# A change to a kernel

A Trainium2 kernel in raw Bass. Each change is traced through the code before it is run; then its result is given, and at the end why.

## The inputs

From the reference program:

~~~python
kernel_name = 'mk_dlrm_tower_d1_rec_r8_1eb9c9'
~~~

The reference program's inputs, by name, type and shape:

~~~text
dense_ctx: float32 [1024, 16]
ids: int32 [1024, 39]
tbl_0: float32 [125000, 16]
tbl_1: float32 [1000, 16]
tbl_2: float32 [1000, 16]
tbl_3: float32 [125000, 16]
tbl_4: float32 [1000, 16]
tbl_5: float32 [125000, 16]
tbl_6: float32 [12500, 16]
tbl_7: float32 [1250, 16]
tbl_8: float32 [1250, 16]
tbl_9: float32 [125000, 16]
tbl_10: float32 [1000, 16]
tbl_11: float32 [1000, 16]
tbl_12: float32 [12500, 16]
tbl_13: float32 [12500, 16]
tbl_14: float32 [12500, 16]
tbl_15: float32 [1000, 16]
tbl_16: float32 [1250, 16]
tbl_17: float32 [125000, 16]
tbl_18: float32 [1000, 16]
tbl_19: float32 [1000, 16]
tbl_20: float32 [125000, 16]
tbl_21: float32 [1000, 16]
tbl_22: float32 [125000, 16]
tbl_23: float32 [1000, 16]
tbl_24: float32 [125000, 16]
tbl_25: float32 [125000, 16]
tbl_26: float32 [12500, 16]
tbl_27: float32 [1000, 16]
tbl_28: float32 [1000, 16]
tbl_29: float32 [125000, 16]
tbl_30: float32 [1000, 16]
tbl_31: float32 [12500, 16]
tbl_32: float32 [1250, 16]
tbl_33: float32 [12500, 16]
tbl_34: float32 [125000, 16]
tbl_35: float32 [12500, 16]
tbl_36: float32 [12500, 16]
tbl_37: float32 [125000, 16]
tbl_38: float32 [125000, 16]
W_top1: float32 [272, 512]
b_top1: float32 [512]
W_top2: float32 [512, 256]
b_top2: float32 [256]
W_top3: float32 [256, 1]
L0_rec_w0: float32 [39, 39, 128]
L0_rec_w1: float32 [39, 64, 128]
L0_rec_w2: float32 [39, 64, 128]
L0_rec_b0: float32 [128]
L0_rec_b1: float32 [128]
L0_rec_b2: float32 [128]
~~~

## The kernel

This version passes the check below.

~~~python
import concourse.bass as bass
from concourse import mybir
FP32 = mybir.dt.float32
FP32R = mybir.dt.float32r
I32 = mybir.dt.int32
ALU = mybir.AluOpType
ACT = mybir.ActivationFunctionType
AX = mybir.AxisListType
B, F, D, S = 1024, 39, 16, 128
HALF = S // 2
CHUNK = 128
CHUNKS = B // CHUNK
QS = 4
SB = CHUNK // QS
N = SB * D
STEPS = CHUNKS * QS
SHIFTS = (F + 1) // 2
SLOTS = S // F
ROWS0 = SLOTS * F
TILES0 = -(-SHIFTS // SLOTS)
LAST0 = (SHIFTS - SLOTS * (TILES0 - 1)) * F
TILES = (F + 1) // 2
LASTT = (F - 2 * (TILES - 1)) * HALF
GT = 2
GROUPS = [(a, a + GT) for a in (*range(0, TILES - 2 * GT, GT), TILES - GT, TILES - 2 * GT)]
NG = len(GROUPS)
TAIL = NG - 2
SPLIT = {1: (0, 1, 2, 3, 6, TAIL), 2: (4, 5, 6, TAIL)}
TWICE = {1: (0, 2, 4, 6), 2: (2, 4, 6)}
POOL_GROUPS = [(0, 4), (4, TILES0)]
G_FIRST = NG
G_STEP = 2 * NG
K_FIRST = len(SPLIT[1])
K_STEP = K_FIRST + len(SPLIT[2])
GATHERS = (26, F)
PAIRS_CUT = 8
RELUS_AFTER = {1: 0, 0: 0, 2: 6}
SUM2_AT = 8
SUM01_AT = 6
RING = 8
HRING = 4
J1, J2, DENSE = 512, 256, 16
MN = 512
def rows_of(layer, tile):
    if layer == 0:
        return LAST0 if tile == TILES0 - 1 else ROWS0
    return LASTT if tile == TILES - 1 else S
def is_split(layer, t):
    if layer == 0:
        return False
    g = next(g for g, (a, b) in enumerate(GROUPS) if a <= t < b)
    return g in SPLIT[layer] and (g != TAIL or t == TILES - 1)
def tile_at(layer, t):
    before = [(l, x) for l in range(3) for x in range(TILES if l else TILES0)]
    before = before[:before.index((layer, t))]
    return sum(is_split(*x) == is_split(layer, t) for x in before)
def build(nc, dense, ids, tables, wa, wb, w1, w2, biases, wt1, bt1, wt2, bt2, wt3, ident, out):
    def sb(name, shape, dt=FP32):
        return nc.alloc_sbuf_tensor(name, shape, dt)
    sem = nc.alloc_semaphore
    x0_dram = nc.dram_tensor("x0_scratch", [STEPS, 2 * F, N], FP32).ap()
    ids_all = sb("ids_all", [CHUNK, CHUNKS, F], I32)
    ids_now = sb("ids_now", [CHUNK, F], I32)
    emb = sb("emb", [CHUNK, F * D])
    x0t = sb("x0t", [F, QS, D, SB])
    eye = sb("eye", [128, 128])
    x0_rep = sb("x0_rep", [ROWS0, N])
    x0_shift = sb("x0_shift", [ROWS0, TILES0, N])
    x0_pair = sb("x0_pair", [S, 2, TILES, N])
    direct01 = sb("direct01", [S, 2, N])
    direct2 = sb("direct2", [S, N])
    logit01 = sb("logit01", [S, B])
    logit2 = sb("logit2", [S, B])
    prod_ptr = nc.sbuf_base
    prod = sb("prod", [S, RING, GT, N])
    low = nc.alloc_sbuf_tensor_at("low", [S, RING, GT, N], FP32R, offset=prod_ptr)
    high = sb("high", [S, HRING, GT, N], FP32R)
    kinds = [is_split(l, t) for l in range(3) for t in range(TILES if l else TILES0)]
    n32, nsp = kinds.count(False), kinds.count(True)
    w_32 = sb("w_32", [S, n32, S])
    w_hi = sb("w_hi", [S, nsp, S], FP32R)
    w_lo = sb("w_lo", [S, nsp, S], FP32R)
    bias = sb("bias", [S, 3])
    bias_t1 = sb("bias_t1", [128, J1 // 128])
    bias_t2 = sb("bias_t2", [128, J2 // 128])
    w_t3 = sb("w_t3", [128, J2 // 128])
    stage = prod[:, :, :, :].rearrange("p r g n -> p (r g n)").rearrange("p (t s) -> p t s", s=S)
    STAGE = {0: 0, 1: 2 * TILES0, 2: 2 * TILES0 + TILES}
    even = x0_pair[:, 0, :, :].rearrange("p t n -> p (t n)")
    odd = x0_pair[:, 1, :, :].rearrange("p t n -> p (t n)")
    w_t1 = even[:, 0:3 * J1].rearrange("p (k j) -> p k j", k=3)
    w_t2 = even[:, 3 * J1:3 * J1 + 4 * J2].rearrange("p (k j) -> p k j", k=4)
    dense_t = even[0:DENSE, 3 * J1 + 4 * J2:3 * J1 + 4 * J2 + B]
    y_row = even[0:1, 3 * J1 + 4 * J2 + B:3 * J1 + 4 * J2 + 2 * B]
    dense_in = even[:, 3 * J1 + 4 * J2 + 2 * B:3 * J1 + 4 * J2 + 2 * B + CHUNKS * DENSE].rearrange(
        "p (c f) -> p c f", f=DENSE)
    h1 = odd[:, 0:4 * B].rearrange("p (m b) -> p m b", m=4)
    h2 = odd[:, 4 * B:6 * B].rearrange("p (m b) -> p m b", m=2)
    z_ps = {l: nc.alloc_psum_tensor(f"z{l}_ps", [S, N], FP32) for l in range(3)}
    tr_ps = [nc.alloc_psum_tensor(f"tr{i}_ps", [S, N], FP32) for i in range(2)]
    x_dup = {l: nc.alloc_psum_tensor(f"x{l}_dup", [S, N], FP32) for l in (1, 2)}
    mlp_ps = list(z_ps.values())
    MR = len(mlp_ps)
    s_ids, s_idsc, s_eye, s_dense = sem("ids_loaded"), sem("ids_copied"), sem("eye_loaded"), sem("dense_loaded")
    s_w, s_bias, s_wz = sem("weights_loaded"), sem("biases_loaded"), sem("weights_zeroed")
    s_xz = sem("x0_pads_zeroed")
    s_ws, s_wp = sem("weights_summed"), sem("weights_ready")
    s_emb = sem("emb_gathered")
    s_tr, s_trc, s_scr = sem("transposed"), sem("transposes_copied"), sem("x0_stored")
    s_shift = sem("shifts_loaded")
    s_pair = [[sem(f"pairs_loaded_{p}_{part}") for part in "ab"] for p in ("even", "odd")]
    s_prod0, s_used0 = sem("layer0_products_ready"), sem("layer0_products_used")
    s_prod, s_used = sem("products_ready"), sem("products_used")
    s_hi, s_lo = sem("high_ready"), sem("low_ready")
    s_z = {l: sem(f"z{l}_ready") for l in range(3)}
    s_x = {1: sem("x1_ready"), 2: sem("x2_ready")}
    s_d = {l: sem(f"direct{l}_ready") for l in range(3)}
    s_sum01, s_sum2 = sem("direct01_summed"), sem("direct2_summed")
    s_wt = sem("mlp_weights_loaded")
    s_dtr, s_dtc = sem("dense_transposed"), sem("dense_copied")
    s_m, s_mr = sem("mlp_product_ready"), sem("mlp_relu_done")
    s_out = sem("y_stored")
    s_pe_note, s_pool_note = sem("transposes_begun"), sem("gathers_begun")
    def layers_of(c, q):
        if c is None:
            return (0, 1)
        return (2,) if q == QS - 1 and isinstance(c, int) and c == CHUNKS - 1 else (0, 2, 1)
    def start_of(c, q, layer):
        if c is None:
            return 0, 0
        g, k = G_FIRST + G_STEP * q + G_STEP * QS * c, K_FIRST + K_STEP * q + K_STEP * QS * c
        return (g, k) if layer in (0, 2) else (g + NG, k + len(SPLIT[2]))
    def step_of(c, q, layer):
        return 0 if c is None else QS * c + (q + (0 if layer == 2 else 1))
    def parity_of(c, q, layer):
        return 0 if c is None else (q + (0 if layer == 2 else 1)) % 2
    def slot_of(c, q, layer):
        last = isinstance(c, int) and c == CHUNKS - 1 and layers_of(c, q) == (2,)
        if c is None or last:
            return start_of(c, q, layer)
        return start_of(0, q, layer)
    block = nc.Block()
    with block:
        @block.sync
        def _(sp):
            sp.dma_start(ids_all[:, :, :], ids.rearrange("(c p) f -> p c f", p=CHUNK)).then_inc(s_ids, 16)
            sp.dma_start(eye[:, :], ident).then_inc(s_eye, 16)
            sp.wait_ge(s_wz, 1)
            full = ROWS0 * (TILES0 - 1)
            sp.dma_start(stage[0:ROWS0, 0:TILES0 - 1, :],
                         wa[0:full, :].rearrange("(t p) s -> p t s", p=ROWS0)).then_inc(s_w, 16)
            sp.dma_start(stage[0:LAST0, TILES0 - 1, :], wa[full:full + LAST0, :]).then_inc(s_w, 16)
            sp.dma_start(stage[F:ROWS0, TILES0, :], wb[F:ROWS0, :]).then_inc(s_w, 16)
            sp.dma_start(stage[0:ROWS0, TILES0 + 1:2 * TILES0 - 1, :],
                         wb[ROWS0:full, :].rearrange("(t p) s -> p t s", p=ROWS0)).then_inc(s_w, 16)
            sp.dma_start(stage[0:LAST0, 2 * TILES0 - 1, :], wb[full:full + LAST0, :]).then_inc(s_w, 16)
            for l, w in ((1, w1), (2, w2)):
                flat = w.rearrange("h k s -> (h k) s")
                n = S * (TILES - 1)
                sp.dma_start(stage[:, STAGE[l]:STAGE[l] + TILES - 1, :],
                             flat[0:n, :].rearrange("(t p) s -> p t s", p=S)).then_inc(s_w, 16)
                sp.dma_start(stage[0:LASTT, STAGE[l] + TILES - 1, :], flat[n:n + LASTT, :]).then_inc(s_w, 16)
            def row(i, r):
                return x0_dram[i, r, :]
            def load_shifts(i):
                for j in range(SLOTS):
                    tiles = len(range(j, SHIFTS, SLOTS))
                    at = row(i, j)
                    sp.dma_start(x0_shift[j * F:(j + 1) * F, 0:tiles, :],
                                 bass.AP(at.tensor, at.offset, [[N, F], [SLOTS * N, tiles], [1, N]])).then_inc(s_shift, 16)
                    sp.dma_start(x0_rep[j * F:(j + 1) * F, :], x0_dram[i, 0:F, :]).then_inc(s_shift, 16)
            def load_pairs(i, parity):
                for part, (t0, t1) in enumerate(((0, PAIRS_CUT), (PAIRS_CUT, TILES))):
                    for j in range(2):
                        tiles = len(range(2 * t0 + j, min(2 * t1, F), 2))
                        at = row(i, 2 * t0 + j)
                        sp.dma_start(x0_pair[j * HALF:(j + 1) * HALF, parity, t0:t0 + tiles, :],
                                     bass.AP(at.tensor, at.offset, [[0, HALF], [2 * N, tiles], [1, N]])
                                     ).then_inc(s_pair[parity][part], 16)
            def chunk(c):
                sp.wait_ge(s_scr, 32 * (c + 1))
                for q in range(QS):
                    i = QS * c + q
                    if not (isinstance(c, int) and i == 0):
                        sp.wait_ge(s_used0, i)
                    load_shifts(i)
                    if not (isinstance(c, int) and i < 2):
                        sp.wait_ge(s_prod, G_STEP * i + (G_FIRST + NG - 2 * G_STEP))
                    load_pairs(i, q % 2)
            sp.wait_ge(s_xz, 1)
            chunk(0)
            with sp.Fori(1, CHUNKS) as c:
                chunk(c)
            sp.wait_ge(s_prod, start_of(CHUNKS - 1, QS - 2, 1)[0])
            sp.dma_start(dense_in, dense.rearrange("(c p) f -> p c f", p=CHUNK)).then_inc(s_dense, 16)
            sp.dma_start(w_t1[:, 0:2, :], wt1[0:2 * S, :].rearrange("(k p) j -> p k j", p=S)).then_inc(s_wt, 16)
            sp.dma_start(w_t1[0:DENSE, 2, :], wt1[2 * S:2 * S + DENSE, :]).then_inc(s_wt, 16)
            sp.dma_start(w_t2, wt2.rearrange("(k p) j -> p k j", p=128)).then_inc(s_wt, 16)
            sp.wait_ge(s_mr, 2 * 4 + 2 * 2 + 2)
            sp.dma_start(out.rearrange("b o -> o b"), y_row[:, :]).then_inc(s_out, 16)
            sp.wait_ge(s_out, 16)
        @block.gpsimd
        def _(pool):
            pool.wait_ge(s_ids, 16)
            def indices(c):
                nc.gpsimd.tensor_copy(ids_now[:, :], ids_all[:, c, :]).then_inc(s_idsc, 1)
                pool.wait_ge(s_idsc, c + 1)
                pool.sem_inc(s_pool_note, 1)
            def gather(f0, f1):
                for f in range(f0, f1):
                    pool.indirect_dma_start(emb[:, f * D:(f + 1) * D], None, tables[f][:, :],
                                            bass.IndirectOffsetOnAxis(ap=ids_now[:, f:f + 1], axis=0)).then_inc(s_emb, 16)
            def store(c):
                pool.wait_ge(s_trc, QS * (c + 1))
                for half in range(2):
                    dst = x0_dram[bass.ds(QS * c, QS), half * F:(half + 1) * F, :]
                    pool.dma_start(dst.rearrange("q f n -> f q n"),
                                   x0t[:, :, :, :].rearrange("f q d b -> f q (d b)")).then_inc(s_scr, 16)
            def products0(step):
                pool.wait_ge(s_shift, 2 * SLOTS * 16 * (step + 1))
                for a, b in POOL_GROUPS:
                    nc.gpsimd.tensor_tensor(x0_shift[:, a:b, :], x0_shift[:, a:b, :],
                                            x0_rep[:, :].unsqueeze(1).to_broadcast([ROWS0, b - a, N]),
                                            ALU.mult).then_inc(s_prod0, 1)
            indices(0)
            gather(0, F)
            store(0)
            products0(0)
            with pool.Fori(0, CHUNKS - 1) as c:
                products0(QS * c + 1)
                pool.wait_ge(s_tr, QS * (c + 1))
                pool.wait_ge(s_emb, 16 * F * (c + 1))
                indices(c + 1)
                gather(0, GATHERS[0])
                products0(QS * c + 2)
                gather(GATHERS[0], GATHERS[1])
                products0(QS * c + 3)
                store(c + 1)
                products0(QS * c + 4)
            for q in range(1, QS):
                products0(QS * (CHUNKS - 1) + q)
        @block.tensor
        def _(pe):
            def transposes(c):
                pe.wait_ge(s_emb, 16 * F * (c + 1))
                rows = emb[:, :].rearrange("b (f d) -> b d f", d=D)
                for r in range(4):
                    if not (isinstance(c, int) and c == 0 and r < 2):
                        pe.wait_ge(s_trc, 4 * c + r - 1)
                    pe.sem_inc(s_pe_note, 1)
                    for d in range(4):
                        last = nc.tensor.transpose(tr_ps[r % 2][0:F, d * CHUNK:(d + 1) * CHUNK],
                                                   rows[:, 4 * r + d, :], eye[:, :])
                    last.then_inc(s_tr, 1)
            def layer(l, c, q, step):
                g0, k0 = start_of(c, q, l)
                sg, sk = slot_of(c, q, l)
                if not (isinstance(step, int) and step == 0):
                    pe.wait_ge(s_d[l], step)
                if l == 0:
                    for g, (a, b) in enumerate(POOL_GROUPS):
                        pe.wait_ge(s_prod0, len(POOL_GROUPS) * step + g + 1)
                        for t in range(a, b):
                            n = rows_of(l, t)
                            last = nc.tensor.matmul(z_ps[l][:, :], w_32[0:n, tile_at(l, t), :], x0_shift[0:n, t, :],
                                                    start=(t == 0), stop=(t == TILES0 - 1))
                    last.then_inc(s_used0, 1)
                    return
                k = 0
                left = sum((3 if rows_of(l, t) > HALF else 2) if is_split(l, t) else 1
                           for t in range(TILES))
                first = [True]
                def product(w, p):
                    nonlocal left
                    left -= 1
                    last = nc.tensor.matmul(z_ps[l][:, :], w, p, start=first[0], stop=(left == 0))
                    first[0] = False
                    return last
                for g, (a, b) in enumerate(GROUPS):
                    slot = (sg + g) % RING
                    if g in SPLIT[l]:
                        hslot = (sk + k) % HRING
                        if g == TAIL:
                            pe.wait_ge(s_prod, g0 + g + 1)
                            for t in range(a, b - 1):
                                product(w_32[0:rows_of(l, t), tile_at(l, t), :], prod[0:rows_of(l, t), slot, t - a, :])
                            at = tile_at(l, b - 1)
                            pe.wait_ge(s_hi, k0 + k + 1)
                            product(w_lo[0:LASTT, at, :], high[0:LASTT, hslot, 0, :])
                            pe.wait_ge(s_lo, k0 + k + 1)
                            last = product(w_hi[:, at, :], high[:, hslot, 0, :])
                        else:
                            pe.wait_ge(s_hi, k0 + k + 1)
                            for t in range(a, b):
                                n, at = rows_of(l, t), tile_at(l, t)
                                product(w_hi[0:n, at, :], high[0:n, hslot, t - a, :])
                                product(w_lo[0:n, at, :], high[0:n, hslot, t - a, :])
                            pe.wait_ge(s_lo, k0 + k + 1)
                            for t in range(a, b):
                                n, at = rows_of(l, t), tile_at(l, t)
                                last = product(w_hi[0:n, at, :], low[0:n, slot, t - a, :])
                        k += 1
                    else:
                        pe.wait_ge(s_prod, g0 + g + 1)
                        for t in range(a, b):
                            n, at = rows_of(l, t), tile_at(l, t)
                            last = product(w_32[0:n, at, :], prod[0:n, slot, t - a, :])
                    last.then_inc(s_used, 1)
            pe.wait_ge(s_eye, 16)
            transposes(0)
            pe.wait_ge(s_wp, 1)
            layer(0, None, 0, 0)
            layer(1, None, 0, 0)
            def body(c, q):
                for l in layers_of(c, q):
                    layer(l, c, q, step_of(c, q, l))
                    if l == 0 and q == 1 and not (isinstance(c, int) and c == CHUNKS - 1):
                        transposes(c + 1)
            with pe.Fori(0, CHUNKS - 1) as c:
                for q in range(QS):
                    body(c, q)
            for q in range(QS):
                body(CHUNKS - 1, q)
            pe.wait_ge(s_dense, 16)
            for r in range(2):
                for j in range(4):
                    last = nc.tensor.transpose(tr_ps[r][0:DENSE, j * CHUNK:(j + 1) * CHUNK],
                                               dense_in[:, 4 * r + j, :], eye[:, :])
                last.then_inc(s_dtr, 1)
            pe.wait_ge(s_wt, 48)
            pe.wait_ge(s_d[2], STEPS)
            pe.wait_ge(s_dtc, 2)
            pe.wait_ge(s_sum01, STEPS + 2)
            pe.wait_ge(s_sum2, STEPS)
            n = 0
            for nb in range(B // MN):
                cols = slice(nb * MN, (nb + 1) * MN)
                for m in range(J1 // 128):
                    if n >= MR:
                        pe.wait_ge(s_mr, n - MR + 1)
                    ps = mlp_ps[n % MR]
                    js = slice(m * 128, (m + 1) * 128)
                    nc.tensor.matmul(ps[:, :], w_t1[:, 0, js], logit01[:, cols], start=True, stop=False)
                    nc.tensor.matmul(ps[:, :], w_t1[:, 1, js], logit2[:, cols], start=False, stop=False)
                    nc.tensor.matmul(ps[:, :], w_t1[0:DENSE, 2, js], dense_t[:, cols],
                                     start=False, stop=True).then_inc(s_m, 1)
                    n += 1
            for nb in range(B // MN):
                cols = slice(nb * MN, (nb + 1) * MN)
                pe.wait_ge(s_mr, 4 * (nb + 1))
                for m in range(J2 // 128):
                    pe.wait_ge(s_mr, n - MR + 1)
                    js = slice(m * 128, (m + 1) * 128)
                    for k in range(4):
                        last = nc.tensor.matmul(mlp_ps[n % MR][:, :], w_t2[:, k, js], h1[:, k, cols],
                                                start=(k == 0), stop=(k == 3))
                    last.then_inc(s_m, 1)
                    n += 1
            for nb in range(B // MN):
                cols = slice(nb * MN, (nb + 1) * MN)
                pe.wait_ge(s_mr, 8 + 2 * (nb + 1))
                pe.wait_ge(s_mr, n - MR + 1)
                for k in range(2):
                    last = nc.tensor.matmul(mlp_ps[n % MR][0:1, :], w_t3[:, k:k + 1], h2[:, k, cols],
                                            start=(k == 0), stop=(k == 1))
                last.then_inc(s_m, 1)
                n += 1
        @block.scalar
        def _(act):
            with nc.allow_non_contiguous_dma("one column of biases"):
                for l in range(3):
                    act.dma_start(bias[:, l:l + 1], biases[l].unsqueeze(1)).then_inc(s_bias, 16)
                act.dma_start(bias_t1[:, :], bt1.rearrange("(m p) -> p m", p=128)).then_inc(s_bias, 16)
                act.dma_start(bias_t2[:, :], bt2.rearrange("(m p) -> p m", p=128)).then_inc(s_bias, 16)
                act.dma_start(w_t3[:, :], wt3.rearrange("(m p) o -> p (m o)", p=128)).then_inc(s_bias, 16)
            def copy_transposes(c):
                if not (isinstance(c, int) and c == 0):
                    act.wait_ge(s_scr, 32 * c)
                for r in range(4):
                    act.wait_ge(s_tr, 4 * c + r + 1)
                    nc.scalar.copy(x0t[:, :, 4 * r:4 * r + 4, :],
                                   tr_ps[r % 2][0:F, :].rearrange("f (d q b) -> f q d b", d=4, q=QS)).then_inc(s_trc, 1)
            def round_high(l, g, c, q):
                g0, k0 = start_of(c, q, l)
                sg, sk = slot_of(c, q, l)
                k = SPLIT[l].index(g)
                a, b = GROUPS[g]
                n = S
                act.wait_ge(s_prod, g0 + g + 1)
                if not (c is None and sk + k < HRING):
                    act.wait_ge(s_used, g0 + g - groups_back(c, q, l, g, HRING) + 1)
                if g == TAIL:
                    nc.scalar.copy(high[0:LASTT, (sk + k) % HRING, 0, :],
                                   prod[0:LASTT, (sg + g) % RING, b - 1 - a, :]).then_inc(s_hi, 1)
                else:
                    nc.scalar.copy(high[0:n, (sk + k) % HRING, 0:b - a, :],
                                   prod[0:n, (sg + g) % RING, 0:b - a, :]).then_inc(s_hi, 1)
            def groups_back(c, q, l, g, back):
                order = [(y, x) for y in (() if c is None else (2, 1)) + layers_of(c, q) if y for x in range(NG)]
                here = at = max(n for n, x in enumerate(order) if x == (l, g))
                while back:
                    at -= 1
                    back -= order[at][1] in SPLIT[order[at][0]]
                return here - at
            def relus(l, groups, step, parity):
                if l == 0:
                    act.wait_ge(s_used0, step + 1)
                else:
                    act.wait_ge(s_used, groups)
                first = isinstance(step, int) and step == 0
                if l < 2:
                    if not first:
                        act.wait_ge(s_prod, G_STEP * step + (G_FIRST - G_STEP + (0 if l == 0 else NG)))
                    nc.scalar.activation(x_dup[l + 1][0:HALF, :], z_ps[l][0:HALF, :], ACT.Relu, bias=bias[0:HALF, l:l + 1])
                    nc.scalar.activation(x_dup[l + 1][HALF:S, :], z_ps[l][0:HALF, :], ACT.Relu,
                                         bias=bias[0:HALF, l:l + 1]).then_inc(s_x[l + 1], 1)
                    act.wait_ge(s_sum01, step + 1)
                    nc.scalar.activation(direct01[l * HALF:(l + 1) * HALF, parity, :], z_ps[l][HALF:S, :], ACT.Relu,
                                         bias=bias[HALF:S, l:l + 1]).then_inc(s_d[l], 1)
                else:
                    if not first:
                        act.wait_ge(s_sum2, step)
                    nc.scalar.activation(direct2[:, :], z_ps[l][:, :], ACT.Relu, bias=bias[:, l:l + 1]).then_inc(s_d[l], 1)
            def flow(layers, c, q, before):
                for l in layers:
                    for g in range(NG if l else 0):
                        if before and g == RELUS_AFTER[before[0]]:
                            relus(*before)
                            if before[0] == 0 and q == 1 and not (isinstance(c, int) and c == CHUNKS - 1):
                                copy_transposes(c + 1)
                            before = None
                        if g in SPLIT[l]:
                            round_high(l, g, c, q)
                    if before:
                        relus(*before)
                    before = (l, start_of(c, q, l)[0] + NG, step_of(c, q, l), parity_of(c, q, l))
            act.wait_ge(s_bias, 96)
            copy_transposes(0)
            flow((0, 1), None, 0, None)
            def body(c, q):
                flow(layers_of(c, q), c, q, (1, start_of(c, q, layers_of(c, q)[0])[0], QS * c + q, q % 2))
            with act.Fori(0, CHUNKS - 1) as c:
                for q in range(QS):
                    body(c, q)
            for q in range(QS):
                body(CHUNKS - 1, q)
            relus(2, start_of(CHUNKS - 1, QS - 1, 2)[0] + NG, STEPS - 1, (STEPS - 1) % 2)
            act.wait_ge(s_prod, start_of(CHUNKS - 1, QS - 2, 1)[0])
            for r in range(2):
                act.wait_ge(s_dtr, r + 1)
                nc.scalar.copy(dense_t[:, r * MN:(r + 1) * MN], tr_ps[r][0:DENSE, :]).then_inc(s_dtc, 1)
            n = 0
            for dst, b_col, m_tiles in ((h1, bias_t1, 4), (h2, bias_t2, 2)):
                for nb in range(B // MN):
                    for m in range(m_tiles):
                        act.wait_ge(s_m, n + 1)
                        nc.scalar.activation(dst[:, m, nb * MN:(nb + 1) * MN], mlp_ps[n % MR][:, :], ACT.Relu,
                                             bias=b_col[:, m:m + 1]).then_inc(s_mr, 1)
                        n += 1
            for nb in range(B // MN):
                act.wait_ge(s_m, n + 1)
                nc.scalar.copy(y_row[:, nb * MN:(nb + 1) * MN], mlp_ps[n % MR][0:1, :]).then_inc(s_mr, 1)
                n += 1
        @block.vector
        def _(dve):
            for t in (TILES0 - 1, TILES0, 2 * TILES0 - 1, STAGE[1] + TILES - 1):
                nc.vector.memset(stage[:, t, :], 0.0)
            nc.vector.memset(stage[:, STAGE[2] + TILES - 1, :], 0.0).then_inc(s_wz, 1)
            nc.vector.memset(x0_shift[:, TILES0 - 1, :], 0.0).then_inc(s_sum01, 2)
            nc.vector.memset(x0_pair[HALF:S, :, TILES - 1, :], 0.0).then_inc(s_xz, 1)
            dve.wait_ge(s_w, 9 * 16)
            nc.vector.tensor_tensor(stage[0:ROWS0, 0:TILES0, :], stage[0:ROWS0, 0:TILES0, :],
                                    stage[0:ROWS0, TILES0:2 * TILES0, :], ALU.add).then_inc(s_ws, 1)
            dve.wait_ge(s_ws, 1)
            def weights_of(split):
                for l in range(3):
                    n = ROWS0 if l == 0 else S
                    for t in range(TILES if l else TILES0):
                        if is_split(l, t) == split:
                            yield stage[0:n, STAGE[l] + t, :], (slice(0, n), tile_at(l, t))
            for raw, at in weights_of(False):
                nc.vector.tensor_copy(w_32[at], raw)
            for raw, at in weights_of(True):
                last = nc.vector.tensor_copy(w_hi[at], raw)
            last.then_inc(s_ws, 1)
            dve.wait_ge(s_ws, 2)
            for raw, at in weights_of(True):
                last = nc.vector.tensor_tensor(w_lo[at], raw, w_hi[at].bitcast(FP32), ALU.subtract)
            last.then_inc(s_ws, 1)
            dve.wait_ge(s_ws, 3)
            for l in (1, 2):
                at = tile_at(l, TILES - 1)
                last = nc.vector.tensor_copy(w_hi[HALF:S, at, :], w_hi[0:HALF, at, :])
            last.then_inc(s_wp, 1)
            dve.wait_ge(s_wp, 1)
            ring = prod[:, :, :, :].rearrange("p r g n -> p (r g) n")
            def products(l, g, groups, c, q, step, parity):
                g0, _ = start_of(c, q, l)
                sg, _ = slot_of(c, q, l)
                a, b = GROUPS[g][0], GROUPS[g + groups - 1][1]
                if not (c is None and g + groups <= RING):
                    dve.wait_ge(s_used, g0 + g + groups - RING)
                slot = (sg + g) % RING
                if g == 0:
                    dve.wait_ge(s_x[l], step + 1)
                for part, first_tile in enumerate((0, PAIRS_CUT)):
                    if l == 1 and a == first_tile:
                        dve.wait_ge(s_pair[parity][part], 16 * (step + 2 - parity))
                nc.vector.tensor_tensor(ring[:, slot * GT:slot * GT + b - a, :], x0_pair[:, parity, a:b, :],
                                        x_dup[l][:, :].unsqueeze(1).to_broadcast([S, b - a, N]),
                                        ALU.mult).then_inc(s_prod, groups)
            def low_parts(l, g, c, q):
                _, k0 = start_of(c, q, l)
                sg, sk = slot_of(c, q, l)
                k = SPLIT[l].index(g)
                a, b = GROUPS[g]
                n = S
                slot = (sg + g) % RING
                dve.wait_ge(s_hi, k0 + k + 1)
                if g == TAIL:
                    hs = (sk + k) % HRING
                    nc.vector.tensor_tensor(high[HALF:S, hs, 0, :], prod[0:LASTT, slot, b - 1 - a, :],
                                            high[0:LASTT, hs, 0, :].bitcast(FP32), ALU.subtract).then_inc(s_lo, 1)
                    return
                nc.vector.tensor_tensor(low[0:n, slot, 0:b - a, :], prod[0:n, slot, 0:b - a, :],
                                        high[0:n, (sk + k) % HRING, 0:b - a, :].bitcast(FP32), ALU.subtract).then_inc(s_lo, 1)
            def sum_direct(src, dst, step, ready, count):
                dve.wait_ge(ready, step + 1)
                nc.vector.tensor_reduce(dst[:, bass.ds(SB * step, SB)], src.rearrange("p (d b) -> p b d", d=D),
                                        AX.X, ALU.add).then_inc(count, 1)
            def flow(layers, c, q):
                due = []
                for l in layers:
                    if l == 0:
                        continue
                    step, parity = step_of(c, q, l), parity_of(c, q, l)
                    g = 0
                    while g < NG:
                        groups = 2 if g in TWICE[l] else 1
                        products(l, g, groups, c, q, step, parity)
                        for at in due:
                            low_parts(*at, c, q)
                        due = [(l, x) for x in range(g, g + groups) if x in SPLIT[l]]
                        g += groups
                        if l == 2 and g == SUM01_AT:
                            sum_direct(direct01[:, parity, :], logit01, step, s_d[1], s_sum01)
                        if l == 1 and g == SUM2_AT and c is not None:
                            sum_direct(direct2[:, :], logit2, step - 1, s_d[2], s_sum2)
            flow((0, 1), None, 0)
            def body(c, q):
                flow(layers_of(c, q), c, q)
            with dve.Fori(0, CHUNKS - 1) as c:
                for q in range(QS):
                    body(c, q)
            for q in range(QS):
                body(CHUNKS - 1, q)
            sum_direct(direct2[:, :], logit2, STEPS - 1, s_d[2], s_sum2)
def kernel(dense_ctx, ids, W_top1, b_top1, W_top2, b_top2, W_top3,
           L0_rec_w0, L0_rec_w1, L0_rec_w2, L0_rec_b0, L0_rec_b1, L0_rec_b2, **tables):
    import numpy as np
    import concourse.bacc as bacc
    from concourse.bass_utils import run_bass_kernel_spmd
    nc = bacc.Bacc("TRN2", target_bir_lowering=False, num_devices=1)
    arrays = {}
    def given(name, a):
        arrays[name] = np.ascontiguousarray(a)
        return nc.dram_tensor(name, arrays[name].shape, mybir.dt.from_np(arrays[name].dtype), kind="ExternalInput").ap()
    h = np.tile(np.arange(F), SHIFTS)
    k = (h + np.repeat(np.arange(SHIFTS), F)) % F
    w0 = np.asarray(L0_rec_w0)
    args = [given("dense_ctx", dense_ctx), given("ids", ids), [given(f"tbl_{f}", tables[f"tbl_{f}"]) for f in range(F)],
            given("w0_hk", w0[h, k]), given("w0_kh", w0[k, h]), given("w1", L0_rec_w1), given("w2", L0_rec_w2),
            [given("b0", L0_rec_b0), given("b1", L0_rec_b1), given("b2", L0_rec_b2)],
            given("w_top1", W_top1), given("b_top1", b_top1), given("w_top2", W_top2), given("b_top2", b_top2),
            given("w_top3", W_top3), given("identity", np.eye(128, dtype=np.float32))]
    out = nc.dram_tensor("y", (B, 1), FP32, kind="ExternalOutput").ap()
    build(nc, *args, out)
    r = run_bass_kernel_spmd(nc, [arrays], core_ids=[0])
    return r.results[0]["y"]
~~~

## The check

Each version is built for the chip and then run in the instruction-level simulator with its race detector on. The run must end, and the outputs must be finite and agree with the reference within bounds. A version can fail by a data race, a semaphore race, a deadlock, NaN or inf, wrong values, a read of memory that it has not written, or a refusal by the build. The simulator fills memory that was never written with NaN and refuses most reads of bytes that still belong to an earlier tile.

## Change 1, to the kernel above

~~~diff
--- before.py
+++ after.py
@@ -28,13 +28,15 @@
 SPLIT = {1: (0, 1, 2, 3, 6, TAIL), 2: (4, 5, 6, TAIL)}
 TWICE = {1: (0, 2, 4, 6), 2: (2, 4, 6)}
 POOL_GROUPS = [(0, 4), (4, TILES0)]
-G_FIRST = NG
+G_FIRST = 2 * NG
 G_STEP = 2 * NG
-K_FIRST = len(SPLIT[1])
-K_STEP = K_FIRST + len(SPLIT[2])
-GATHERS = (26, F)
-PAIRS_CUT = 8
-RELUS_AFTER = {1: 0, 0: 0, 2: 6}
+K_FIRST = 2 * len(SPLIT[1])
+K_STEP = len(SPLIT[1]) + len(SPLIT[2])
+GATHERS = 20
+PAIRS = (0, 6, 12, TILES)
+RELU0_AFTER = 5
+RELU2_AFTER = 6
+TR_AT = 1
 SUM2_AT = 8
 SUM01_AT = 6
 RING = 8
@@ -108,7 +110,7 @@
     s_emb = sem("emb_gathered")
     s_tr, s_trc, s_scr = sem("transposed"), sem("transposes_copied"), sem("x0_stored")
     s_shift = sem("shifts_loaded")
-    s_pair = [[sem(f"pairs_loaded_{p}_{part}") for part in "ab"] for p in ("even", "odd")]
+    s_pair = [[sem(f"pairs_loaded_{p}_{part}") for part in range(len(PAIRS) - 1)] for p in ("even", "odd")]
     s_prod0, s_used0 = sem("layer0_products_ready"), sem("layer0_products_used")
     s_prod, s_used = sem("products_ready"), sem("products_used")
     s_hi, s_lo = sem("high_ready"), sem("low_ready")
@@ -124,21 +126,18 @@
     def layers_of(c, q):
         if c is None:
             return (0, 1)
-        return (2,) if q == QS - 1 and isinstance(c, int) and c == CHUNKS - 1 else (0, 2, 1)
+        return (2,) if q >= QS - 2 and isinstance(c, int) and c == CHUNKS - 1 else (0, 2, 1)
     def start_of(c, q, layer):
         if c is None:
-            return 0, 0
+            return NG * q, len(SPLIT[1]) * q
         g, k = G_FIRST + G_STEP * q + G_STEP * QS * c, K_FIRST + K_STEP * q + K_STEP * QS * c
+        if isinstance(c, int) and c == CHUNKS - 1 and q == QS - 1:
+            return g - NG, k - len(SPLIT[1])
         return (g, k) if layer in (0, 2) else (g + NG, k + len(SPLIT[2]))
     def step_of(c, q, layer):
-        return 0 if c is None else QS * c + (q + (0 if layer == 2 else 1))
-    def parity_of(c, q, layer):
-        return 0 if c is None else (q + (0 if layer == 2 else 1)) % 2
+        return q if c is None else QS * c + (q + (0 if layer == 2 else 2))
     def slot_of(c, q, layer):
-        last = isinstance(c, int) and c == CHUNKS - 1 and layers_of(c, q) == (2,)
-        if c is None or last:
-            return start_of(c, q, layer)
-        return start_of(0, q, layer)
+        return start_of(c if c is None or layers_of(c, q) == (2,) else 0, q, layer)
     block = nc.Block()
     with block:
         @block.sync
@@ -170,7 +169,9 @@
                                  bass.AP(at.tensor, at.offset, [[N, F], [SLOTS * N, tiles], [1, N]])).then_inc(s_shift, 16)
                     sp.dma_start(x0_rep[j * F:(j + 1) * F, :], x0_dram[i, 0:F, :]).then_inc(s_shift, 16)
             def load_pairs(i, parity):
-                for part, (t0, t1) in enumerate(((0, PAIRS_CUT), (PAIRS_CUT, TILES))):
+                for part, (t0, t1) in enumerate(zip(PAIRS, PAIRS[1:])):
+                    if not (isinstance(i, int) and i < 2):
+                        sp.wait_ge(s_prod, G_STEP * i + (G_FIRST - 2 * G_STEP + (NG if t1 == TILES else t1 // GT)))
                     for j in range(2):
                         tiles = len(range(2 * t0 + j, min(2 * t1, F), 2))
                         at = row(i, 2 * t0 + j)
@@ -184,14 +185,12 @@
                     if not (isinstance(c, int) and i == 0):
                         sp.wait_ge(s_used0, i)
                     load_shifts(i)
-                    if not (isinstance(c, int) and i < 2):
-                        sp.wait_ge(s_prod, G_STEP * i + (G_FIRST + NG - 2 * G_STEP))
                     load_pairs(i, q % 2)
             sp.wait_ge(s_xz, 1)
             chunk(0)
             with sp.Fori(1, CHUNKS) as c:
                 chunk(c)
-            sp.wait_ge(s_prod, start_of(CHUNKS - 1, QS - 2, 1)[0])
+            sp.wait_ge(s_prod, start_of(CHUNKS - 1, QS - 2, 2)[0] + NG)
             sp.dma_start(dense_in, dense.rearrange("(c p) f -> p c f", p=CHUNK)).then_inc(s_dense, 16)
             sp.dma_start(w_t1[:, 0:2, :], wt1[0:2 * S, :].rearrange("(k p) j -> p k j", p=S)).then_inc(s_wt, 16)
             sp.dma_start(w_t1[0:DENSE, 2, :], wt1[2 * S:2 * S + DENSE, :]).then_inc(s_wt, 16)
@@ -226,18 +225,19 @@
             gather(0, F)
             store(0)
             products0(0)
+            products0(1)
             with pool.Fori(0, CHUNKS - 1) as c:
-                products0(QS * c + 1)
                 pool.wait_ge(s_tr, QS * (c + 1))
                 pool.wait_ge(s_emb, 16 * F * (c + 1))
                 indices(c + 1)
-                gather(0, GATHERS[0])
+                gather(0, GATHERS)
                 products0(QS * c + 2)
-                gather(GATHERS[0], GATHERS[1])
+                gather(GATHERS, F)
                 products0(QS * c + 3)
                 store(c + 1)
                 products0(QS * c + 4)
-            for q in range(1, QS):
+                products0(QS * c + 5)
+            for q in range(2, QS):
                 products0(QS * (CHUNKS - 1) + q)
         @block.tensor
         def _(pe):
@@ -309,12 +309,13 @@
             pe.wait_ge(s_eye, 16)
             transposes(0)
             pe.wait_ge(s_wp, 1)
-            layer(0, None, 0, 0)
-            layer(1, None, 0, 0)
+            for step in range(2):
+                layer(0, None, step, step)
+                layer(1, None, step, step)
             def body(c, q):
                 for l in layers_of(c, q):
                     layer(l, c, q, step_of(c, q, l))
-                    if l == 0 and q == 1 and not (isinstance(c, int) and c == CHUNKS - 1):
+                    if l == 0 and q == TR_AT and not (isinstance(c, int) and c == CHUNKS - 1):
                         transposes(c + 1)
             with pe.Fori(0, CHUNKS - 1) as c:
                 for q in range(QS):
@@ -396,13 +397,15 @@
                     nc.scalar.copy(high[0:n, (sk + k) % HRING, 0:b - a, :],
                                    prod[0:n, (sg + g) % RING, 0:b - a, :]).then_inc(s_hi, 1)
             def groups_back(c, q, l, g, back):
-                order = [(y, x) for y in (() if c is None else (2, 1)) + layers_of(c, q) if y for x in range(NG)]
+                before = (1,) * q if c is None else (1, 2) if q == QS - 1 and layers_of(c, q) == (2,) else (1,)
+                order = [(y, x) for y in before + layers_of(c, q) if y for x in range(NG)]
                 here = at = max(n for n, x in enumerate(order) if x == (l, g))
                 while back:
                     at -= 1
                     back -= order[at][1] in SPLIT[order[at][0]]
+                assert at >= 0
                 return here - at
-            def relus(l, groups, step, parity):
+            def relus(l, step, parity, groups=None):
                 if l == 0:
                     act.wait_ge(s_used0, step + 1)
                 else:
@@ -410,7 +413,8 @@
                 first = isinstance(step, int) and step == 0
                 if l < 2:
                     if not first:
-                        act.wait_ge(s_prod, G_STEP * step + (G_FIRST - G_STEP + (0 if l == 0 else NG)))
+                        act.wait_ge(s_prod, NG if l == 0 and isinstance(step, int) and step == 1
+                                    else G_STEP * step + (G_FIRST + (-2 * G_STEP if l == 0 else NG - G_STEP)))
                     nc.scalar.activation(x_dup[l + 1][0:HALF, :], z_ps[l][0:HALF, :], ACT.Relu, bias=bias[0:HALF, l:l + 1])
                     nc.scalar.activation(x_dup[l + 1][HALF:S, :], z_ps[l][0:HALF, :], ACT.Relu,
                                          bias=bias[0:HALF, l:l + 1]).then_inc(s_x[l + 1], 1)
@@ -421,31 +425,40 @@
                     if not first:
                         act.wait_ge(s_sum2, step)
                     nc.scalar.activation(direct2[:, :], z_ps[l][:, :], ACT.Relu, bias=bias[:, l:l + 1]).then_inc(s_d[l], 1)
-            def flow(layers, c, q, before):
-                for l in layers:
-                    for g in range(NG if l else 0):
-                        if before and g == RELUS_AFTER[before[0]]:
-                            relus(*before)
-                            if before[0] == 0 and q == 1 and not (isinstance(c, int) and c == CHUNKS - 1):
-                                copy_transposes(c + 1)
-                            before = None
-                        if g in SPLIT[l]:
-                            round_high(l, g, c, q)
-                    if before:
-                        relus(*before)
-                    before = (l, start_of(c, q, l)[0] + NG, step_of(c, q, l), parity_of(c, q, l))
             act.wait_ge(s_bias, 96)
             copy_transposes(0)
-            flow((0, 1), None, 0, None)
+            relus(0, 0, 0)
+            for g in SPLIT[1]:
+                round_high(1, g, None, 0)
+            relus(1, 0, 0, NG)
+            relus(0, 1, 1)
+            for g in SPLIT[1]:
+                round_high(1, g, None, 1)
             def body(c, q):
-                flow(layers_of(c, q), c, q, (1, start_of(c, q, layers_of(c, q)[0])[0], QS * c + q, q % 2))
+                start = start_of(c, q, 2)[0]
+                layers = layers_of(c, q)
+                for g in range(NG):
+                    if g == RELU0_AFTER and 0 in layers:
+                        relus(0, QS * c + (q + 2), q % 2)
+                        if q == TR_AT and not (isinstance(c, int) and c == CHUNKS - 1):
+                            copy_transposes(c + 1)
+                    if g in SPLIT[2]:
+                        round_high(2, g, c, q)
+                if 1 in layers or q == QS - 2:
+                    relus(1, QS * c + (q + 1), (q + 1) % 2, start)
+                for g in range(NG if 1 in layers else 0):
+                    if g == RELU2_AFTER:
+                        relus(2, QS * c + q, q % 2, start + NG)
+                    if g in SPLIT[1]:
+                        round_high(1, g, c, q)
+                if 1 not in layers:
+                    relus(2, QS * c + q, q % 2, start + NG)
             with act.Fori(0, CHUNKS - 1) as c:
                 for q in range(QS):
                     body(c, q)
             for q in range(QS):
                 body(CHUNKS - 1, q)
-            relus(2, start_of(CHUNKS - 1, QS - 1, 2)[0] + NG, STEPS - 1, (STEPS - 1) % 2)
-            act.wait_ge(s_prod, start_of(CHUNKS - 1, QS - 2, 1)[0])
+            act.wait_ge(s_prod, start_of(CHUNKS - 1, QS - 2, 2)[0] + NG)
             for r in range(2):
                 act.wait_ge(s_dtr, r + 1)
                 nc.scalar.copy(dense_t[:, r * MN:(r + 1) * MN], tr_ps[r][0:DENSE, :]).then_inc(s_dtc, 1)
@@ -498,13 +511,13 @@
                 g0, _ = start_of(c, q, l)
                 sg, _ = slot_of(c, q, l)
                 a, b = GROUPS[g][0], GROUPS[g + groups - 1][1]
-                if not (c is None and g + groups <= RING):
+                if not (c is None and g0 + g + groups <= RING):
                     dve.wait_ge(s_used, g0 + g + groups - RING)
                 slot = (sg + g) % RING
                 if g == 0:
                     dve.wait_ge(s_x[l], step + 1)
-                for part, first_tile in enumerate((0, PAIRS_CUT)):
-                    if l == 1 and a == first_tile:
+                for part, first_tile in enumerate(PAIRS[:-1]):
+                    if l == 1 and a <= first_tile < b:
                         dve.wait_ge(s_pair[parity][part], 16 * (step + 2 - parity))
                 nc.vector.tensor_tensor(ring[:, slot * GT:slot * GT + b - a, :], x0_pair[:, parity, a:b, :],
                                         x_dup[l][:, :].unsqueeze(1).to_broadcast([S, b - a, N]),
@@ -533,7 +546,7 @@
                 for l in layers:
                     if l == 0:
                         continue
-                    step, parity = step_of(c, q, l), parity_of(c, q, l)
+                    step, parity = step_of(c, q, l), q % 2
                     g = 0
                     while g < NG:
                         groups = 2 if g in TWICE[l] else 1
@@ -545,8 +558,11 @@
                         if l == 2 and g == SUM01_AT:
                             sum_direct(direct01[:, parity, :], logit01, step, s_d[1], s_sum01)
                         if l == 1 and g == SUM2_AT and c is not None:
-                            sum_direct(direct2[:, :], logit2, step - 1, s_d[2], s_sum2)
+                            sum_direct(direct2[:, :], logit2, step - 2, s_d[2], s_sum2)
+                if layers == (2,):
+                    sum_direct(direct2[:, :], logit2, step, s_d[2], s_sum2)
             flow((0, 1), None, 0)
+            flow((0, 1), None, 1)
             def body(c, q):
                 flow(layers_of(c, q), c, q)
             with dve.Fori(0, CHUNKS - 1) as c:
@@ -554,7 +570,6 @@
                     body(c, q)
             for q in range(QS):
                 body(CHUNKS - 1, q)
-            sum_direct(direct2[:, :], logit2, STEPS - 1, s_d[2], s_sum2)
 def kernel(dense_ctx, ids, W_top1, b_top1, W_top2, b_top2, W_top3,
            L0_rec_w0, L0_rec_w1, L0_rec_w2, L0_rec_b0, L0_rec_b1, L0_rec_b2, **tables):
     import numpy as np
~~~

### Trace

1. The diff, in order.
- Constants: `G_FIRST` becomes 20 and `K_FIRST` 12; `K_STEP` stays 10. `PAIRS`, `TR_AT`, `RELU0_AFTER` and `RELU2_AFTER` are new.
- `s_pair` has three parts per parity.
- `layers_of`, `start_of`, `step_of` and `slot_of` put layers 0 and 1 two steps ahead of layer 2; `parity_of` goes.
- SP: `load_pairs` waits on `s_prod` per part; the final wait before the MLP loads into `even` moves.
- Pool: `products0(1)` moves to the prologue, and the gather split is at 20.
- PE: two prologue steps.
- ACT: `groups_back`, the waits in `relus`, and an explicit body (`x_dup`, `direct01`, `direct2`, `high`).
- DVE: product waits, `step - 2` for `direct2`, sums at the tail, two prologue flows.

2. Numbering. TILES=20, NG=10, TAIL=8; group 8 is tiles 18-19 and group 9 is 16-17. DVE order is L1(0) 0-10, L1(1) 10-20, then for each i L2(i) at 20+20i and L1(i+2) at 30+20i.
- `start_of(None, 1)` gives (10, 6). The first body gives (20, 12).
- Chunk 7: q=1 has L2 at 600 and L1(31) at 610-620. q=2 has L2(30) at 620, k 312. q=3 has 640-10=630 and 322-6=316, which follow 630 and 312+4.
- Slots: 80c is a multiple of 8 and 40c of 4, so `start_of(0, q)` keeps the slots. Every base is even, so doubles start at an even slot and never run past slot 7.

3. Pair loads: can SP overwrite tiles still being read? The load of step i replaces step i-2, whose last reader is L2(i-2) at 20i-20. The waits are 20i-20 plus 3, 6 and 10, against tiles 0-5 (groups 0-2), 6-11 (groups 3-5) and 12-19 (groups 6-9). At i=2 they are 23, 26 and 30. Each covers its tiles.
- Part 2, j=1 is `range(25, 39, 2)`, seven tiles, 12-18; tile 19's upper half keeps the memset zeros.
- DVE: `a <= first_tile < b` meets part 0 at groups 0-1, part 1 at 2-3 (tiles 4-7), part 2 at 6-7. Two DMAs per part give 32 per load, and `16 * (step + 2 - parity)` is 32 for steps 0 and 1, 64 for 2 and 3. Groups 8 and 9 follow on the same engine.

4. `x_dup`: does a relu write a bank that DVE still reads? `relus(0, s)` overwrites what L1(s-1) reads, ending at 20s-20; the wait is 20s+20-40, with NG=10 for s=1. At s=2 it is 20. `relus(1, s)` follows L2(s-1), which ends at 20s+10; the wait is 20s+20+10-20. At s=31 both are 630. The Trainium skill's PSUM page makes two engines in one bank and quadrant an error, and these waits separate them.

5. z banks. `relus(1, i+1, ..., start)` waits for used 20+20i, the end of L1(i+1); the prologue uses 10. `relus(2, i)` waits for start+10, the end of L2(i): 630 and 640 at the tail. PE re-enters each bank only after `s_d[l] >= step`, incremented on the last read of the bank.

6. `direct01` has two parities, and layer 0 is now two ahead. Does `relus(0, i+2)` overwrite step i unsummed? It waits `s_sum01 >= i+3`; with the initial 2, that means i+1 sums, step i included. Can this cycle? DVE sums step i after L2 groups 4-5 and needs `s_d[1] >= i+1`, which `relus(1, i)` gave in body i-1. ACT reaches the relu after only `round_high(2, 4)`, whose product is issued before that sum. No cycle. `relus(1, i+1)` needs i sums, up to step i-1, the same parity.

7. `direct2`. `relus(2, i)` needs i sums. DVE sums i in L1(i+2) at g=8, needing `s_d[2] >= i+1`; ACT gives it before `round_high(1, 6)`, after groups 0-3, whose products came earlier. Steps 0-29 are summed there, and 30 and 31 by `layers == (2,)`. Final counts are 32 for `s_sum2` and 34 for `s_sum01`, as PE expects.

8. `high` ring. `before` is () and (1,) in the prologue, (1,) normally, (1, 2) for the last trip: the sequence L1(31), L2(30), L2(31). `max` picks the latest occurrence. In prologue step 1, four splits back from (1,0) is (1,2), whose k is 2 against 6: both slot 2. L1(0) group 6 (k=4) waits for group 0. PE can release that one, since DVE issues its low part after products 2-3. For `prod`, the condition with `g0` makes step 1 wait 12-8=4 first; only step 0 skips.

9. Layer 0 and gathers. Pool makes steps 0, 1, then 4c+2 to 4c+5, ending at 29, then 30 and 31. `products0(1)` needs `load_shifts(1)`, which needs `s_used0 >= 1`, hence L0(0) only. PE's L0(4c+3) precedes `transposes(c+1)` at q=1, and Pool has issued both gathers and `products0(4c+3)` before `store(c+1)`. ACT copies at g=5 of that body, which step 6 shows reachable. SP's `load_shifts(4c+4)` needs that store and the pair load of 4c+3, gated by L2(4c+1), which needs only work already issued. `load_pairs(i)` comes before L1(i), in the body whose L2(i-2) products open it. So Pool, SP, PE and ACT form no ring of waits. Gathers still overwrite `emb` only after `s_tr >= 4(c+1)`.

10. Does the tail overwrite live pairs? `even` is last read by L2(30), ending at 630; SP and ACT wait for 630, and L2(31) reads parity 1. `h1` in `odd` is written after the MLP matmuls, which wait `s_d[2] >= 32`, after all products. `mlp_ps` banks are freed through `s_sum01 >= 34` and `s_d[2]`.

11. Names: no use of `parity_of`, `PAIRS_CUT` or `RELUS_AFTER` is left. SBUF shapes are unchanged; two semaphores more leave the count below the 256 on the core, of which some are reserved. Operands keep engine and memory.

12. Forecast. No step left a fault. The riskiest new access is `relus(0, i+2)` writing `x_dup[1]` and `direct01` two steps ahead, closed by `s_prod >= 20(i+2)-20` and `act.wait_ge(s_sum01, step + 1)`. The version should pass.

Verdict before the run: it passes the check (chance of passing: 91 in 100).

### Result

The version passed the check.

## Why change 1 passed

A near version failed with a data race:

~~~text
RaceCondition: Single-core race (core 0)
READ(x0_pair) without proper synchronization with prior op WRITE(x0_pair) that updates pairs_loaded_even_1 to 16, but this READ only waited on pairs_loaded_even_1 >= 0. The prior op is SDMA packets on HWDGE queue of SP (qSPDynamicHW) engines 0,1,2,3,4,5,6,7,8,9,10,11,12,13,14,15 (#17 on engine 0).
Prior Instruction I-75 :  SP DMACopy out=[dt.float32@x0_pair_set+3072:[[20480, 64], [512, 6], [1, 512]]] in=[dt.float32@x0_scratch_set+6144:[[0, 64], [1024, 6], [1, 512]]] queue=qSPDynamicHW mode=Copy oob_is_err=True cce_op=AluOpType.bypass single_packet=False ant_dge_precooked=False  update:S[pairs_loaded_even_1]+=16
[cut]
~~~

From that version to this one:

~~~diff
--- before.py
+++ after.py
@@ -32,5 +32,5 @@
 G_STEP = 2 * NG
 K_FIRST = 2 * len(SPLIT[1])
-K_STEP = K_FIRST + len(SPLIT[2])
+K_STEP = len(SPLIT[1]) + len(SPLIT[2])
 GATHERS = 20
 PAIRS = (0, 6, 12, TILES)
@@ -518,5 +518,5 @@
                     dve.wait_ge(s_x[l], step + 1)
                 for part, first_tile in enumerate(PAIRS[:-1]):
-                    if l == 1 and a == first_tile:
+                    if l == 1 and a <= first_tile < b:
                         dve.wait_ge(s_pair[parity][part], 16 * (step + 2 - parity))
                 nc.vector.tensor_tensor(ring[:, slot * GT:slot * GT + b - a, :], x0_pair[:, parity, a:b, :],
~~~

The near version broke at the pair loads. They now come in three parts cut at tiles 0, 6 and 12, while layer 1 forms its first eight groups as doubles covering tiles 0-3, 4-7, 8-11 and 12-15. No double starts at tile 6.

The near version tested `a == first_tile`. That matches parts 0 and 2 and misses part 1, so DVE read tiles 6-11 with no wait on that part. Its message fits this. The write starts at offset 3072, which is 6 × 512, covers six tiles and raises `pairs_loaded_even_1`, while the read had waited for only 0. The reading instruction is not printed, but it is likely the double over tiles 4-7.

In this version `a <= first_tile < b` holds for part 1 at a=4, b=8. DVE then waits for `16 * (step + 2 - parity)`, which is 32 at step 0: both of the part's DMAs. The old cut at tile 8 was itself the start of a double, so equality was enough there.

The other differing line is a separate fault that the message does not report. With `K_FIRST` at 12, `K_STEP = K_FIRST + len(SPLIT[2])` is 16 where each body makes 10 splits, so from the second body on the counts awaited on `s_hi` and `s_lo` run ahead of the increments. It has no part in the pair waits.

The rule comes from the message and the code: a read must be ordered after its load's completion, here by DVE's wait for the semaphore its load raises. The Trainium skill's DMA page likewise says that only the full increment shows the data has landed.

The trace in hindsight. The forecast was right. Step 3 decided it: it placed the part 1 wait at groups 2-3 (tiles 4-7), counted 32 per load, and matched SP's 23, 26 and 30 at step 2 with the last readers. Step 12 named another access as riskiest, but step 3 had already closed the one that failed in the near version. The pass settles, for the simulator, the doubts over the relus running two steps ahead, the `high` ring and the Pool, SP, PE and ACT waits. The chip was not run.

To carry over. When a load is cut into more parts, check for each part that some consumer waits on its semaphore at or before the first tile it reads, above all where a cut falls inside a double rather than at its start.
